# A change to a kernel

A Trainium2 kernel in raw Bass. Each change is traced through the code before it is run; then its result is given, and at the end why.

## The inputs

From the reference program:

~~~python
kernel_name = 'mk_dlrm_tower_d1_rec_r8_7a28a4'
~~~

The reference program's inputs, by name, type and shape:

~~~text
dense_ctx: float32 [512, 16]
ids: int32 [512, 26]
tbl_0: float32 [1250, 32]
tbl_1: float32 [125000, 32]
tbl_2: float32 [125000, 32]
tbl_3: float32 [1250, 32]
tbl_4: float32 [1000, 32]
tbl_5: float32 [1000, 32]
tbl_6: float32 [12500, 32]
tbl_7: float32 [12500, 32]
tbl_8: float32 [1250, 32]
tbl_9: float32 [1250, 32]
tbl_10: float32 [1250, 32]
tbl_11: float32 [1250, 32]
tbl_12: float32 [125000, 32]
tbl_13: float32 [1000, 32]
tbl_14: float32 [125000, 32]
tbl_15: float32 [1000, 32]
tbl_16: float32 [12500, 32]
tbl_17: float32 [12500, 32]
tbl_18: float32 [1250, 32]
tbl_19: float32 [1250, 32]
tbl_20: float32 [125000, 32]
tbl_21: float32 [125000, 32]
tbl_22: float32 [1250, 32]
tbl_23: float32 [125000, 32]
tbl_24: float32 [1000, 32]
tbl_25: float32 [1000, 32]
W_top1: float32 [272, 512]
b_top1: float32 [512]
W_top2: float32 [512, 256]
b_top2: float32 [256]
W_top3: float32 [256, 1]
L0_rec_W1: float32 [128, 26, 26]
L0_rec_b1: float32 [128]
L0_rec_W2: float32 [128, 128, 26]
L0_rec_b2: float32 [128]
~~~

## The kernel

This version passes the check below.

~~~python
from contextlib import ExitStack
import concourse.bass as bass
from concourse import mybir
F32 = mybir.dt.float32
U32 = mybir.dt.uint32
ALU = mybir.AluOpType
ACT = mybir.ActivationFunctionType
def dlrm_cin_tower(nc, dense_ctx, ids, tables, w_top1, b_top1, w_top2, b_top2, w_top3, w1, b1, w2, b2, out):
    P = 128
    BATCH, FIELDS = ids.shape
    K = tables[0].shape[1]
    H1, H2 = w1.shape[0], w2.shape[0]
    DENSE = dense_ctx.shape[1]
    TOP1, TOP2 = w_top2.shape
    TILES = BATCH // P
    QUADS = P // K
    BL = P // QUADS
    C = FIELDS // 2
    ND = C // 2 + 1
    WRAP = ND - 1
    PAIRS = ND * C
    LIN = -(-PAIRS // 32) * 32
    ROWS = LIN + C
    HALF = P // 2
    COLS = FIELDS + 1
    GROUP = 4
    GROUPS = BL // GROUP
    EXT = 2 * C - 1
    CW = 2 * PAIRS + 1
    XG = -(-C // QUADS)
    MID1 = TOP1 // P
    MID2 = TOP2 // P
    CROSS = C * C
    PER_BANK = 512 // P
    assert (P, K, H1, H2) == (128, 32, 128, 128) and FIELDS == 2 * C and C % 2 == 1 and ROWS <= P
    with ExitStack() as ctx:
        def sb(name, shape, dt=F32):
            return ctx.enter_context(nc.sbuf_tensor(name, shape, dt))
        def bank(name):
            return ctx.enter_context(nc.psum_tensor(name, [P, 512], F32))
        def sem(name):
            return ctx.enter_context(nc.semaphore(name))
        ids_sb = sb("ids_sb", [P, TILES, FIELDS], U32)
        rows_sb = sb("rows_sb", [P, TILES, FIELDS * K])
        feat = sb("feat", [P, 2, 2, ROWS + WRAP, BL])
        diag = sb("diag", [P, 2, BL, QUADS, COLS])
        mom_x = sb("mom_x", [ROWS, 2, C + 1, P])
        mom_s = sb("mom_s", [P, C, P])
        mom_l = sb("mom_l", [P, XG, P])
        coef = sb("coef", [P, FIELDS, CW])
        stack = sb("stack", [P, C, 2, HALF])
        coef_x = sb("coef_x", [PAIRS, 2, C, P])
        coef_s = sb("coef_s", [P, C, P])
        startup = feat[:, 1].rearrange("p c r b -> p (c r b)")
        w2_nat = startup[:, 0:H1 * FIELDS].rearrange("h (m l) -> h m l", l=FIELDS)
        w2T = startup[:, H1 * FIELDS:2 * H1 * FIELDS].rearrange("m (l h) -> m l h", l=FIELDS)
        w1_sb = sb("w1_sb", [P, FIELDS, FIELDS])
        w1s = sb("w1s", [P, CW])
        cross = sb("cross", [P, 2, EXT, C])
        cross_l = sb("cross_l", [P, XG * QUADS, 32])
        bsum = sb("bsum", [P, P])
        bsumT = sb("bsumT", [P, P])
        w1T = sb("w1T", [PAIRS, 2, P])
        crossT = sb("crossT", [P, XG, P])
        ident = sb("ident", [P, P])
        bias_in = sb("bias_in", [P, 2])
        bias_z = sb("bias_z", [P, 2])
        dense_sb = sb("dense_sb", [P, TILES, DENSE])
        denseT = sb("denseT", [32, BATCH])
        wt1 = sb("wt1", [P, 2, TOP1])
        wt1d = sb("wt1d", [DENSE + 1, TOP1])
        wt2 = sb("wt2", [P, MID1, TOP2])
        wt3 = sb("wt3", [P, MID2])
        bt2 = sb("bt2", [P, MID2])
        z_sb = sb("z_sb", [P, 2, P])
        h1_sb = sb("h1_sb", [P, MID1 * P])
        h2_sb = sb("h2_sb", [P, MID2, P])
        y_sb = sb("y_sb", [1, BATCH])
        ring = [bank(f"ring{i}") for i in range(4)]
        z_ps = [bank(f"z{n + 1}_ps") for n in range(2)]
        h1_ps = bank("h1_ps")
        h2_ps = bank("h2_ps")
        y_ps = h2_ps[0:1, MID2 * P:(MID2 + 1) * P]
        s_ids = sem("s_ids")
        s_w1 = sem("s_w1")
        s_w2 = sem("s_w2")
        s_dense = sem("s_dense")
        s_top = sem("s_top")
        s_rows = [[sem(f"s_rows{t}{x}") for x in "AB"] for t in range(TILES)]
        s_zero = sem("s_zero")
        s_clear = sem("s_clear")
        s_w1s = sem("s_w1s")
        s_w2T_pe = sem("s_w2T_pe")
        s_w2T = sem("s_w2T")
        s_own_pe = sem("s_own_pe")
        s_own = sem("s_own")
        s_other_pe = sem("s_other_pe")
        s_other = sem("s_other")
        s_bsum = sem("s_bsum")
        s_fold = sem("s_fold")
        s_gap = sem("s_gap")
        s_lin = sem("s_lin")
        s_ct_pe = sem("s_ct_pe")
        s_ct_act = sem("s_ct_act")
        s_ct_dve = sem("s_ct_dve")
        s_dense_pe = sem("s_dense_pe")
        s_denseT = sem("s_denseT")
        s_fieldsT = sem("s_fieldsT")
        s_wrap = sem("s_wrap")
        s_pairs = sem("s_pairs")
        s_diag = sem("s_diag")
        s_mom_pe = sem("s_mom_pe")
        s_mom = sem("s_mom")
        s_z1_pe = sem("s_z1_pe")
        s_z_pe = sem("s_z_pe")
        s_z = sem("s_z")
        s_h1_pe = sem("s_h1_pe")
        s_h1 = sem("s_h1")
        s_h2_pe = sem("s_h2_pe")
        s_h2 = sem("s_h2")
        s_y_pe = sem("s_y_pe")
        s_y = sem("s_y")
        s_out = sem("s_out")
        BANKS_W2T = -(-FIELDS // PER_BANK)
        OWN_PER_BANK = 2
        WARM = 24
        OTHER_PER_BANK = 3
        own_banks = [range(f, min(f + OWN_PER_BANK, FIELDS)) for f in range(0, FIELDS, OWN_PER_BANK)]
        in_turn = [c * C + a for a in range(C) for c in range(2)]
        other_banks = [in_turn[n:n + OTHER_PER_BANK] for n in range(0, FIELDS, OTHER_PER_BANK)]
        flat = lambda ap: ap.rearrange("r l h -> r (l h)")
        turn_banks = []
        for c in range(2):
            for l0 in range(0, C, PER_BANK):
                l1 = min(l0 + PER_BANK, C)
                turn_banks.append(([coef[:, (1 - c) * C + l, c * PAIRS:(c + 1) * PAIRS] for l in range(l0, l1)], PAIRS,
                                   flat(coef_x[:, c, l0:l1, :])))
        turn_banks.append(([w1s[:, c * PAIRS:(c + 1) * PAIRS] for c in range(2)], PAIRS, flat(w1T[:, :, :])))
        turn_banks.append(([cross_l[:, g * QUADS:(g + 1) * QUADS, :].rearrange("m j i -> m (j i)")
                            for g in range(XG)], P, flat(crossT[:, :, :])))
        for l0 in range(0, C, PER_BANK):
            l1 = min(l0 + PER_BANK, C)
            turn_banks.append(([stack[:, l].rearrange("h c r -> h (c r)") for l in range(l0, l1)], P,
                               flat(coef_s[:, l0:l1, :])))
        turn_banks.append(([bsum[:, :]], P, bsumT[:, :]))
        folds = []
        def other_name(d, s):
            down, up = (s, d - s) if s <= d else (C - s, s - d)
            if s <= d:
                names = [(down, 0, d), (up, s, 0)]
            else:
                names = [(up, d, 0), (down, s, d)]
            return sorted(names, key=lambda n: n[0])
        for d in range(HALF // C, ND):
            for s in range(C):
                for i in range(C):
                    if d * C + i < HALF:
                        continue
                    d2, shift, l_shift = next(n for n in other_name(d, s) if n[0] * C + (i + n[1]) % C < HALF)
                    folds.append((d, s, i, d2, (i + shift) % C, (i + l_shift) % C))
        fold_runs = {}
        for d, s, i, d2, i2, l2 in folds:
            src, dst = ((i + s) % C, d * C + i), (l2, d2 * C + i2)
            runs = fold_runs.setdefault((d2, (l2 - i2) % C), {}).setdefault((d, s), [])
            if runs:
                s0, t0, n = runs[-1]
                if src == (s0[0] + n, s0[1] + n) and dst == (t0[0] + n, t0[1] + n):
                    runs[-1] = (s0, t0, n + 1)
                    continue
            runs.append((src, dst, 1))
        fold_rounds = []
        for by_source in fold_runs.values():
            for n, runs in enumerate(by_source.values()):
                if n == len(fold_rounds):
                    fold_rounds.append([])
                fold_rounds[n] += runs
        FOLDS = 1 + len(fold_rounds)
        WHOLE = [(0, 0, COLS), (1, 0, COLS)]
        SPLIT = [(0, 0, C), (0, C, COLS), (1, 0, COLS)]
        passes = [WHOLE] * (TILES - 1) + [SPLIT]
        banks_before = [GROUPS * sum(len(p) for p in passes[:t]) for t in range(TILES + 1)]
        turn_ps = [z_ps[0], z_ps[1], h1_ps, h2_ps]
        EARLY = len(turn_ps)
        turn_ps += [ring[n % 4] for n in range(EARLY, len(turn_banks))]
        on_act = [n < EARLY or n % 2 == 0 for n in range(len(turn_banks))]
        def turned(eng, upto):
            eng.wait_ge(s_ct_act, sum(on_act[:upto]))
            if upto > EARLY + 1:
                eng.wait_ge(s_ct_dve, upto - sum(on_act[:upto]))
        block = ctx.enter_context(nc.Block())
        @block.sync
        def _(sp):
            sp.dma_start(ids_sb[:, :, :], ids.bitcast(U32).rearrange("(t p) f -> p t f", p=P)).then_inc(s_ids, 16)
            sp.dma_start(w1_sb[:, :, :], w1).then_inc(s_w1, 16)
            with nc.allow_non_contiguous_dma(reason="a few hundred biases"):
                sp.dma_start(bias_in[:, 0:1], b1.rearrange("(p a) -> p a", a=1)).then_inc(s_w1, 16)
                sp.dma_start(bias_in[:, 1:2], b2.rearrange("(p a) -> p a", a=1)).then_inc(s_w1, 16)
                sp.dma_start(w2_nat, w2).then_inc(s_w2, 16)
                sp.dma_start(dense_sb[:, :, :], dense_ctx.rearrange("(t p) f -> p t f", p=P)).then_inc(s_dense, 16)
                sp.dma_start(wt1[:, :, :], w_top1[0:2 * P, :].rearrange("(c p) n -> p c n", p=P)).then_inc(s_top, 16)
                sp.dma_start(wt1d[0:DENSE, :], w_top1[2 * P:2 * P + DENSE, :]).then_inc(s_top, 16)
                sp.dma_start(wt1d[DENSE:DENSE + 1, :], b_top1.rearrange("(a n) -> a n", a=1)).then_inc(s_top, 16)
                sp.dma_start(wt2[:, :, :], w_top2.rearrange("(c p) n -> p c n", p=P)).then_inc(s_top, 16)
                sp.dma_start(wt3[:, :], w_top3.rearrange("(c p) a -> p (c a)", p=P)).then_inc(s_top, 16)
                sp.dma_start(bt2[:, :], b_top2.rearrange("(c p) -> p c", p=P)).then_inc(s_top, 16)
            sp.wait_ge(s_y, TILES)
            sp.dma_start(out.rearrange("b a -> a b"), y_sb[:, :]).then_inc(s_out, 16)
            sp.wait_ge(s_out, 16)
        @block.gpsimd
        def _(pool):
            nc.gpsimd.memset(ident[:, :], 0.0).then_inc(s_zero, 1)
            pool.wait_ge(s_zero, 1)
            nc.gpsimd.affine_select(out=ident[:, :], in_=ident[:, :], compare_op=ALU.not_equal, fill=1.0, base=0,
                                    pattern=[[-1, P]], channel_multiplier=1).then_inc(s_zero, 1)
            pool.wait_ge(s_ids, 16)
            for t in range(TILES):
                for f in range(FIELDS):
                    nc.gpsimd.indirect_dma_start(
                        rows_sb[:, t, f * K:(f + 1) * K], None, tables[f],
                        bass.IndirectOffsetOnAxis(ap=ids_sb[:, t, f:f + 1], axis=0)).then_inc(s_rows[t][f // C], 16)
        @block.scalar
        def _(act):
            def copy_diag(t):
                if t <= 1:
                    act.wait_ge(s_clear, 2 * (t + 1))
                if t >= 2:
                    act.wait_ge(s_mom_pe, banks_before[t - 1])
                for c in range(2):
                    act.wait_ge(s_fieldsT, 2 * t + c + 1)
                    for q in range(QUADS):
                        src = feat[q * K:(q + 1) * K, t % 2, c, LIN:ROWS, :]
                        dst = diag[q * K:(q + 1) * K, t % 2, :, q, c * C:(c + 1) * C].rearrange("p b i -> p i b")
                        nc.scalar.copy(dst, src).then_inc(s_diag, 1)
            def copy_moments(t):
                for n in range(len(passes[t]) * GROUPS):
                    (c, c0, c1), g = passes[t][n // GROUPS], n % GROUPS
                    n += banks_before[t]
                    act.wait_ge(s_mom_pe, n + 1)
                    if n == banks_before[t] and t >= 1:
                        act.wait_ge(s_z_pe, t)
                        act.wait_ge(s_lin, 2 * t)
                    src = ring[n % 4][:, 0:GROUP * QUADS * (c1 - c0)].rearrange(
                        "r (b q l) -> r b q l", b=GROUP, q=QUADS)
                    samples = lambda ap: ap.rearrange("r l (q g b) -> r g b q l", q=QUADS, b=GROUP)[:, g]
                    last = None
                    if c0 <= c * C < c1:
                        last = nc.scalar.copy(samples(mom_s[c * HALF:(c + 1) * HALF]),
                                              src[0:HALF, :, :, c * C - c0:(c + 1) * C - c0])
                    if c == 0 and c1 == COLS:
                        last = nc.scalar.copy(samples(mom_x[:, 0]), src[0:ROWS, :, :, C - c0:])
                    if c == 1:
                        nc.scalar.copy(samples(mom_x[:, 1, 0:C]), src[0:ROWS, :, :, 0:C])
                        last = nc.scalar.copy(samples(mom_x[:, 1, C:C + 1]), src[0:ROWS, :, :, FIELDS:COLS])
                    last.then_inc(s_mom, 1)
            def copy_z(t):
                if t >= 1:
                    act.wait_ge(s_h1_pe, MID1 * t)
                for n in range(2):
                    act.wait_ge(s_z1_pe if n == 0 else s_z_pe, t + 1)
                    nc.scalar.activation(z_sb[:, n, :], z_ps[n][:, 0:P], ACT.Identity,
                                         bias=bias_z[:, n:n + 1]).then_inc(s_z, 1)
            def copy_turned(first, end):
                for n in range(first, end):
                    group, rows, dst = turn_banks[n]
                    if on_act[n]:
                        act.wait_ge(s_ct_pe, n + 1)
                        nc.scalar.copy(dst, turn_ps[n][0:rows, 0:len(group) * P]).then_inc(s_ct_act, 1)
            for n in range(BANKS_W2T):
                f0, f1 = n * PER_BANK, min((n + 1) * PER_BANK, FIELDS)
                act.wait_ge(s_w2T_pe, n + 1)
                nc.scalar.copy(w2T[:, f0:f1, :].rearrange("m l h -> m (l h)"),
                               ring[n % 4][:, 0:(f1 - f0) * P]).then_inc(s_w2T, 1)
            for n, fs in enumerate(own_banks):
                act.wait_ge(s_own_pe, n + 1)
                nc.scalar.copy(coef[:, fs[0]:fs[-1] + 1, :].rearrange("h l r -> h (l r)"),
                               ring[n % 4][:, 0:len(fs) * CW]).then_inc(s_own, 1)
            copy_diag(0)
            copy_turned(0, EARLY)
            copy_moments(0)
            copy_turned(EARLY, len(turn_banks))
            for t in range(1, TILES):
                copy_diag(t)
                if t == 1:
                    act.wait_ge(s_w1s, 1)
                copy_z(t - 1)
                copy_moments(t)
            copy_z(TILES - 1)
        @block.vector
        def _(dve):
            def clear_diag(u):
                nc.vector.memset(diag[:, u].rearrange("p b q l -> p (b q l)"), 0.0).then_inc(s_clear, 1)
                dve.wait_ge(s_clear, 2 * u + 1)
                for q in range(QUADS):
                    last = nc.vector.memset(diag[q * K:(q + 1) * K, u, :, q, FIELDS], 1.0)
                last.then_inc(s_clear, 1)
            clear_diag(0)
            dve.wait_ge(s_w1, 48)
            nc.vector.tensor_scalar(bias_z[:, :], bias_in[:, :], float(K), None, ALU.mult).then_inc(s_w1s, 1)
            whole = w1_sb[:, :, :].rearrange("m i j -> m (i j)")
            clique_step = C * (FIELDS + 1)
            def diagonal(i0, j0, n):
                at = whole[:, i0 * FIELDS + j0:].unsqueeze(1)
                return bass.AP(at.tensor, at.offset, [list(at.ap[0]), [clique_step, 2], [FIELDS + 1, n]])
            for d in range(ND):
                for i0, i1 in ((0, C - d), (C - d, C)):
                    if i0 == i1:
                        continue
                    j0 = (i0 + d) % C
                    dst = w1s[:, 0:2 * PAIRS].rearrange("m (c r) -> m c r", c=2)[:, :, d * C + i0:d * C + i1]
                    if d == 0:
                        nc.vector.tensor_copy(dst, diagonal(i0, j0, i1 - i0))
                    else:
                        nc.vector.tensor_tensor(dst, diagonal(i0, j0, i1 - i0), diagonal(j0, i0, i1 - i0), ALU.add)
            nc.vector.tensor_copy(w1s[:, 2 * PAIRS:CW], bias_in[:, 0:1]).then_inc(s_w1s, 1)
            for c in range(2):
                x = slice(c * C, (c + 1) * C)
                y = slice((1 - c) * C, (2 - c) * C)
                nc.vector.tensor_tensor(cross[:, c, WRAP:WRAP + C, :], w1_sb[:, x, y],
                                        w1_sb[:, y, x].rearrange("m j i -> m i j"), ALU.add).then_inc(s_w1s, 1)
            dve.wait_ge(s_w1s, 4)
            for c in range(2):
                nc.vector.tensor_copy(cross[:, c, 0:WRAP, :], cross[:, c, C:C + WRAP, :])
                nc.vector.tensor_copy(cross[:, c, WRAP + C:EXT, :], cross[:, c, WRAP:2 * WRAP, :]).then_inc(s_w1s, 1)
            nc.vector.memset(cross_l[:, :, :], 0.0)
            nc.vector.memset(bsum[:, :], 0.0)
            nc.vector.memset(mom_l[:, :, :], 0.0)
            nc.vector.memset(denseT[:, :], 1.0).then_inc(s_w1s, 1)
            nc.vector.memset(feat[:, 0, :, PAIRS:LIN, :], 0.0).then_inc(s_gap, 1)
            dve.wait_ge(s_w1s, 7)
            nc.vector.tensor_copy(cross_l[:, 0:C, 0:C], cross[:, 0, WRAP:WRAP + C, :].rearrange("m i l -> m l i"))
            clear_diag(1)
            dve.wait_ge(s_dense_pe, 1)
            nc.vector.tensor_copy(denseT[0:DENSE, :], h1_ps[0:DENSE, 0:BATCH]).then_inc(s_denseT, 1)
            def pair_rows(t, c):
                return feat[:, t % 2, c].rearrange("p r b -> p (r b)")
            def fields_of(t, c):
                if t == 1 and c == 0:
                    dve.wait_ge(s_other_pe, len(other_banks))
                    nc.vector.memset(feat[:, 1, :, PAIRS:LIN, :], 0.0).then_inc(s_gap, 1)
                if t >= 2 and c == 0:
                    dve.wait_ge(s_mom_pe, banks_before[t - 1])
                    dve.wait_ge(s_diag, 2 * QUADS * (t - 1))
                f = pair_rows(t, c)
                dve.wait_ge(s_rows[t][c], 16 * C)
                nc.vector.transpose(f[:, LIN * BL:ROWS * BL],
                                    rows_sb[:, t, c * C * K:(c + 1) * C * K]).then_inc(s_fieldsT, 1)
            def products_of(t, c):
                f = pair_rows(t, c)
                dve.wait_ge(s_fieldsT, 2 * t + c + 1)
                nc.vector.tensor_copy(f[:, ROWS * BL:(ROWS + WRAP) * BL],
                                      f[:, LIN * BL:(LIN + WRAP) * BL]).then_inc(s_wrap, 1)
                dve.wait_ge(s_wrap, 2 * t + c + 1)
                one = f[:, LIN * BL:ROWS * BL].unsqueeze(1)
                two = bass.AP(one.tensor, one.offset, [list(one.ap[0]), [BL, ND], [1, C * BL]])
                dst = f[:, 0:PAIRS * BL].rearrange("p (d ib) -> p d ib", d=ND)
                nc.vector.tensor_tensor(dst, one.to_broadcast([P, ND, C * BL]), two, ALU.mult).then_inc(s_pairs, 1)
            def fields(t):
                for c in range(2):
                    fields_of(t, c)
            def products(t):
                for c in range(2):
                    products_of(t, c)
            def copy_lin(t):
                for c in range(2):
                    dve.wait_ge(s_mom, banks_before[t + 1] - GROUPS * (1 - c))
                    if t >= 1 and c == 0:
                        dve.wait_ge(s_z_pe, t)
                    if c == 0:
                        for j in range(QUADS):
                            n = len(range(j, C, QUADS))
                            nc.vector.tensor_copy(mom_l[32 * j:32 * j + C, 0:n, :], mom_x[LIN:ROWS, 0, j:C:QUADS, :])
                    q = 32 * (1 + c)
                    nc.vector.tensor_copy(mom_l[q:q + C, XG - 1, :], mom_x[LIN:ROWS, c, C, :]).then_inc(s_lin, 1)
            def relu1(t):
                for m in range(MID1):
                    dve.wait_ge(s_h1_pe, MID1 * (t + 1))
                    if t >= 1 and m == 0:
                        dve.wait_ge(s_h2_pe, t)
                    nc.vector.tensor_scalar(h1_sb[:, m * P:(m + 1) * P], h1_ps[:, m * P:(m + 1) * P], 0.0, None,
                                            ALU.max).then_inc(s_h1, 1)
            def relu2(t):
                dve.wait_ge(s_h2_pe, t + 1)
                if t >= 1:
                    dve.wait_ge(s_y_pe, t)
                for m in range(MID2):
                    nc.vector.tensor_scalar(h2_sb[:, m, :], h2_ps[:, m * P:(m + 1) * P], bt2[:, m:m + 1], 0.0,
                                            ALU.add, ALU.max).then_inc(s_h2, 1)
            done = 0
            for n, fs in enumerate(other_banks):
                if n == len(other_banks) - 2:
                    fields(0)
                dve.wait_ge(s_other_pe, n + 1)
                if n == 0:
                    dve.wait_ge(s_own, len(own_banks))
                for k, f in enumerate(fs):
                    c, a = divmod(f, C)
                    got = ring[n % 4][:, k * CROSS:(k + 1) * CROSS].rearrange("h (u l) -> h u l", u=C)
                    ls = slice((1 - c) * C, (2 - c) * C)
                    table = coef[:, ls, c * PAIRS:(c + 1) * PAIRS].rearrange("h l r -> h r l")
                    if done >= 2:
                        dve.wait_ge(s_other, done - 1)
                    parts = [(table[:, a:a + C * (ND - 1) + 1:C, :], got[:, WRAP:, :])]
                    down = min(WRAP, a)
                    if down:
                        r0 = (C - 1) * 1 + a
                        parts.append((table[:, r0:r0 + (C - 1) * (down - 1) + 1:C - 1, :],
                                      got[:, WRAP - 1 - (down - 1):WRAP, :][:, ::-1, :]))
                    if down < WRAP:
                        r0 = (C - 1) * (down + 1) + C + a
                        cnt = WRAP - down
                        parts.append((table[:, r0:r0 + (C - 1) * (cnt - 1) + 1:C - 1, :],
                                      got[:, 0:cnt, :][:, ::-1, :]))
                    for dst, src in parts:
                        last = nc.vector.tensor_tensor(dst, dst, src, ALU.add)
                    last.then_inc(s_other, 1)
                    done += 1
            def copy_turned(first, end):
                for n in range(first, end):
                    group, rows, dst = turn_banks[n]
                    if not on_act[n]:
                        dve.wait_ge(s_ct_pe, n + 1)
                        nc.vector.tensor_copy(dst, turn_ps[n][0:rows, 0:len(group) * P]).then_inc(s_ct_dve, 1)
            products(0)
            for c in range(2):
                q = 32 * (1 + c)
                last = nc.vector.tensor_copy(bsum[:, q:q + C], coef[:, c * C:(c + 1) * C, 2 * PAIRS])
            last.then_inc(s_bsum, 1)
            def steps(ap, clique_step, step, n):
                return bass.AP(ap.tensor, ap.offset, [list(ap.ap[0]), [clique_step, 2], [step, n]])
            def fold():
                rows = lambda c: coef[:, c * C:(c + 1) * C, c * PAIRS:c * PAIRS + HALF]
                for c in range(2):
                    last = nc.vector.tensor_copy(stack[:, :, c, :], rows(c))
                last.then_inc(s_fold, 1)
                dve.wait_ge(s_fold, 1)
                for n, runs in enumerate(fold_rounds):
                    if n >= 1:
                        dve.wait_ge(s_fold, n + 1)
                    for (l1, r1), (l2, r2), count in runs:
                        dst = steps(stack[:, l2, 0, r2:], HALF, 2 * HALF + 1, count)
                        src = steps(coef[:, l1, r1:], C * CW + PAIRS, CW + 1, count)
                        last = nc.vector.tensor_tensor(dst, dst, src, ALU.add)
                    last.then_inc(s_fold, 1)
            fold()
            copy_turned(EARLY, len(turn_banks))
            copy_lin(0)
            def finish(t):
                relu1(t)
                relu2(t)
                dve.wait_ge(s_y_pe, t + 1)
                nc.vector.tensor_copy(y_sb[:, t * P:(t + 1) * P], y_ps).then_inc(s_y, 1)
            for t in range(1, TILES):
                if t == TILES - 1:
                    for c in range(2):
                        fields_of(t, c)
                        products_of(t, c)
                else:
                    fields(t)
                    products(t)
                if t == 1:
                    dve.wait_ge(s_top, 96)
                finish(t - 1)
                copy_lin(t)
            finish(TILES - 1)
        @block.tensor
        def _(pe):
            pe.wait_ge(s_zero, 2)
            for n in range(WARM):
                nc.tensor.matmul(z_ps[0][:, 0:P], ident[:, :], ident[:, :], start=True, stop=True)
            pe.wait_ge(s_w2, 16)
            for n in range(BANKS_W2T):
                if n >= 4:
                    pe.wait_ge(s_w2T, n - 3)
                for k, f in enumerate(range(n * PER_BANK, min((n + 1) * PER_BANK, FIELDS))):
                    last = nc.tensor.transpose(ring[n % 4][:, k * P:(k + 1) * P], w2_nat[:, :, f], ident[:, :])
                last.then_inc(s_w2T_pe, 1)
            pe.wait_ge(s_dense, 16)
            for t in range(TILES):
                last = nc.tensor.transpose(h1_ps[0:DENSE, t * P:(t + 1) * P], dense_sb[:, t, :], ident[:, :])
            last.then_inc(s_dense_pe, 1)
            pe.wait_ge(s_w1s, 2)
            for n, fs in enumerate(own_banks):
                pe.wait_ge(s_w2T, min(BANKS_W2T, BANKS_W2T - 2 + n))
                if n >= 4:
                    pe.wait_ge(s_own, n - 3)
                for k, f in enumerate(fs):
                    last = nc.tensor.matmul(ring[n % 4][:, k * CW:(k + 1) * CW], w2T[:, f, :], w1s[:, :],
                                            start=True, stop=True)
                last.then_inc(s_own_pe, 1)
            pe.wait_ge(s_own, len(own_banks))
            pe.wait_ge(s_w1s, 6)
            for n, fs in enumerate(other_banks):
                if n >= 4:
                    pe.wait_ge(s_other, OTHER_PER_BANK * (n - 3))
                for k, f in enumerate(fs):
                    c, a = divmod(f, C)
                    last = nc.tensor.matmul(ring[n % 4][:, k * CROSS:(k + 1) * CROSS], w2T[:, f, :],
                                            cross[:, c, a:a + C, :].rearrange("m x l -> m (x l)"),
                                            start=True, stop=True)
                last.then_inc(s_other_pe, 1)
            pe.wait_ge(s_other, FIELDS)
            def moments(t, between):
                if t <= 1:
                    pe.wait_ge(s_gap, t + 1)
                for n in range(len(passes[t]) * GROUPS):
                    (c, c0, c1), g = passes[t][n // GROUPS], n % GROUPS
                    if n in between:
                        between[n](t - 1)
                    if g == 0:
                        pe.wait_ge(s_diag, QUADS * (2 * t + (1 if c1 == C else 2)))
                        pe.wait_ge(s_pairs, 2 * t + c + 1)
                    if n >= 4 or t >= 1:
                        pe.wait_ge(s_mom, banks_before[t] + n - 3)
                    bank_n = ring[(banks_before[t] + n) % 4]
                    width = QUADS * (c1 - c0)
                    for b in range(GROUP):
                        s = g * GROUP + b
                        out_ap = bank_n[0:ROWS, b * width:(b + 1) * width].rearrange("r (q l) -> r q l", q=QUADS)
                        last = nc.tensor.matmul(out_ap, feat[:, t % 2, c, 0:ROWS, s], diag[:, t % 2, s, :, c0:c1],
                                                start=True, stop=True)
                    last.then_inc(s_mom_pe, 1)
            def contract(t):
                if t >= 1:
                    pe.wait_ge(s_z, 2 * t)
                x_terms = [[(coef_x[:, c, l, :], mom_x[0:PAIRS, c, l, :]) for l in range(C)] for c in range(2)]
                s_terms = [(coef_s[:, l, :], mom_s[:, l, :]) for l in range(C)]
                z1_terms = [(w1T[:, c, :], mom_x[0:PAIRS, c, C, :]) for c in range(2)]
                z1_terms += [(crossT[:, g, :], mom_l[:, g, :]) for g in range(XG)]
                def add(n, terms, start, stop):
                    for k, (w, m) in enumerate(terms):
                        last = nc.tensor.matmul(z_ps[n][:, 0:P], w, m, start=(start and k == 0),
                                                stop=(stop and k == len(terms) - 1))
                    return last
                pe.wait_ge(s_mom, banks_before[t + 1] - GROUPS)
                add(1, x_terms[0], True, False)
                pe.wait_ge(s_mom, banks_before[t + 1])
                add(1, x_terms[1], False, False)
                pe.wait_ge(s_lin, 2 * (t + 1))
                add(0, z1_terms, True, True).then_inc(s_z1_pe, 1)
                add(1, s_terms + [(bsumT[:, :], mom_l[:, XG - 1, :])], False, True).then_inc(s_z_pe, 1)
            def hidden1(t):
                if t == 0:
                    pe.wait_ge(s_top, 96)
                    pe.wait_ge(s_denseT, 1)
                if t >= 1:
                    pe.wait_ge(s_h1, MID1 * t)
                for k in range(3):
                    if k >= 1:
                        pe.wait_ge(s_z, 2 * t + k)
                    for m in range(MID1):
                        w, x = ((wt1d[:, m * P:(m + 1) * P], denseT[0:DENSE + 1, t * P:(t + 1) * P]) if k == 0
                                else (wt1[:, k - 1, m * P:(m + 1) * P], z_sb[:, k - 1, :]))
                        last = nc.tensor.matmul(h1_ps[:, m * P:(m + 1) * P], w, x, start=(k == 0 and m == 0),
                                                stop=(k == 2), skip_group_check=True)
                        if k == 2:
                            last.then_inc(s_h1_pe, 1)
            def hidden2(t):
                if t >= 1:
                    pe.wait_ge(s_y, t)
                for k in range(MID1):
                    pe.wait_ge(s_h1, MID1 * t + k + 1)
                    for m in range(MID2):
                        last = nc.tensor.matmul(h2_ps[:, m * P:(m + 1) * P], wt2[:, k, m * P:(m + 1) * P],
                                                h1_sb[:, k * P:(k + 1) * P], start=(k == 0 and m == 0),
                                                stop=(k == MID1 - 1), skip_group_check=True)
                last.then_inc(s_h2_pe, 1)
            def outputs(t):
                pe.wait_ge(s_h2, MID2 * (t + 1))
                for m in range(MID2):
                    last = nc.tensor.matmul(y_ps, wt3[:, m:m + 1], h2_sb[:, m, :],
                                            start=(m == 0), stop=(m == MID2 - 1))
                last.then_inc(s_y_pe, 1)
            def turn(first, end):
                for n in range(first, end):
                    if n >= EARLY + 4:
                        mine = sum(on_act[:n - 3]) if on_act[n - 4] else n - 3 - sum(on_act[:n - 3])
                        pe.wait_ge(s_ct_act if on_act[n - 4] else s_ct_dve, mine)
                    for k, src in enumerate(turn_banks[n][0]):
                        last = nc.tensor.transpose(turn_ps[n][0:turn_banks[n][1], k * P:(k + 1) * P], src, ident[:, :])
                    last.then_inc(s_ct_pe, 1)
            turn(0, EARLY)
            moments(0, {})
            pe.wait_ge(s_mom, banks_before[1])
            pe.wait_ge(s_bsum, 1)
            pe.wait_ge(s_fold, FOLDS)
            turn(EARLY, len(turn_banks))
            turned(pe, len(turn_banks))
            contract(0)
            for t in range(1, TILES):
                moments(t, {GROUPS // 2: hidden1, GROUPS: hidden2, 3 * GROUPS // 2: outputs})
                contract(t)
            hidden1(TILES - 1)
            hidden2(TILES - 1)
            outputs(TILES - 1)
_TABLES = [f"tbl_{i}" for i in range(26)]
_INS = ["dense_ctx", "ids", *_TABLES, "W_top1", "b_top1", "W_top2", "b_top2", "W_top3",
        "L0_rec_W1", "L0_rec_b1", "L0_rec_W2", "L0_rec_b2"]
def kernel(**inputs):
    import numpy as _np
    import concourse.bacc as _bacc
    from concourse import mybir as _mybir
    from concourse.bass_utils import run_bass_kernel_spmd as _run
    nc = _bacc.Bacc("TRN2", target_bir_lowering=False, num_devices=1)
    arrays, args = {}, {}
    for name in _INS:
        a = _np.ascontiguousarray(inputs[name])
        arrays[f"in_{name}_dram"] = a
        args[name] = nc.dram_tensor(f"in_{name}_dram", a.shape, _mybir.dt.from_np(a.dtype), kind="ExternalInput").ap()
    batch = inputs["ids"].shape[0]
    out = nc.dram_tensor("out_0_dram", (batch, 1), _mybir.dt.float32, kind="ExternalOutput").ap()
    dlrm_cin_tower(nc, args["dense_ctx"], args["ids"], [args[n] for n in _TABLES], args["W_top1"], args["b_top1"],
                   args["W_top2"], args["b_top2"], args["W_top3"], args["L0_rec_W1"], args["L0_rec_b1"],
                   args["L0_rec_W2"], args["L0_rec_b2"], out)
    r = _run(nc, [arrays], core_ids=[0])
    return r.results[0]["out_0_dram"]
~~~

## The check

Each version is built for the chip and then run in the instruction-level simulator with its race detector on. The run must end, and the outputs must be finite and agree with the reference within bounds. A version can fail by a data race, a semaphore race, a deadlock, NaN or inf, wrong values, a read of memory that it has not written, or a refusal by the build. The simulator fills memory that was never written with NaN and refuses most reads of bytes that still belong to an earlier tile.

## Change 1, to the kernel above

~~~diff
--- before.py
+++ after.py
@@ -130,14 +130,14 @@
         other_banks = [in_turn[n:n + OTHER_PER_BANK] for n in range(0, FIELDS, OTHER_PER_BANK)]
         flat = lambda ap: ap.rearrange("r l h -> r (l h)")
         turn_banks = []
+        turn_banks.append(([w1s[:, c * PAIRS:(c + 1) * PAIRS] for c in range(2)], PAIRS, flat(w1T[:, :, :])))
+        turn_banks.append(([cross_l[:, g * QUADS:(g + 1) * QUADS, :].rearrange("m j i -> m (j i)")
+                            for g in range(XG)], P, flat(crossT[:, :, :])))
         for c in range(2):
             for l0 in range(0, C, PER_BANK):
                 l1 = min(l0 + PER_BANK, C)
                 turn_banks.append(([coef[:, (1 - c) * C + l, c * PAIRS:(c + 1) * PAIRS] for l in range(l0, l1)], PAIRS,
                                    flat(coef_x[:, c, l0:l1, :])))
-        turn_banks.append(([w1s[:, c * PAIRS:(c + 1) * PAIRS] for c in range(2)], PAIRS, flat(w1T[:, :, :])))
-        turn_banks.append(([cross_l[:, g * QUADS:(g + 1) * QUADS, :].rearrange("m j i -> m (j i)")
-                            for g in range(XG)], P, flat(crossT[:, :, :])))
         for l0 in range(0, C, PER_BANK):
             l1 = min(l0 + PER_BANK, C)
             turn_banks.append(([stack[:, l].rearrange("h c r -> h (c r)") for l in range(l0, l1)], P,
@@ -175,17 +175,15 @@
                     fold_rounds.append([])
                 fold_rounds[n] += runs
         FOLDS = 1 + len(fold_rounds)
-        WHOLE = [(0, 0, COLS), (1, 0, COLS)]
-        SPLIT = [(0, 0, C), (0, C, COLS), (1, 0, COLS)]
-        passes = [WHOLE] * (TILES - 1) + [SPLIT]
-        banks_before = [GROUPS * sum(len(p) for p in passes[:t]) for t in range(TILES + 1)]
-        turn_ps = [z_ps[0], z_ps[1], h1_ps, h2_ps]
-        EARLY = len(turn_ps)
-        turn_ps += [ring[n % 4] for n in range(EARLY, len(turn_banks))]
-        on_act = [n < EARLY or n % 2 == 0 for n in range(len(turn_banks))]
+        MOM_BANKS = 2 * GROUPS
+        FIRST = 2
+        LATE = len(turn_banks) - 1 - -(-C // PER_BANK)
+        spare = [h1_ps, h2_ps, z_ps[0], z_ps[1]]
+        turn_ps = [spare[n % 4] for n in range(LATE - 4)] + [ring[n % 4] for n in range(len(turn_banks) - LATE + 4)]
+        on_act = [n < LATE or n % 2 == 0 for n in range(len(turn_banks))]
         def turned(eng, upto):
             eng.wait_ge(s_ct_act, sum(on_act[:upto]))
-            if upto > EARLY + 1:
+            if upto > sum(on_act[:upto]):
                 eng.wait_ge(s_ct_dve, upto - sum(on_act[:upto]))
         block = ctx.enter_context(nc.Block())
         @block.sync
@@ -224,7 +222,7 @@
                 if t <= 1:
                     act.wait_ge(s_clear, 2 * (t + 1))
                 if t >= 2:
-                    act.wait_ge(s_mom_pe, banks_before[t - 1])
+                    act.wait_ge(s_mom_pe, MOM_BANKS * (t - 1))
                 for c in range(2):
                     act.wait_ge(s_fieldsT, 2 * t + c + 1)
                     for q in range(QUADS):
@@ -232,26 +230,21 @@
                         dst = diag[q * K:(q + 1) * K, t % 2, :, q, c * C:(c + 1) * C].rearrange("p b i -> p i b")
                         nc.scalar.copy(dst, src).then_inc(s_diag, 1)
             def copy_moments(t):
-                for n in range(len(passes[t]) * GROUPS):
-                    (c, c0, c1), g = passes[t][n // GROUPS], n % GROUPS
-                    n += banks_before[t]
-                    act.wait_ge(s_mom_pe, n + 1)
-                    if n == banks_before[t] and t >= 1:
+                for n in range(MOM_BANKS):
+                    c, g = divmod(n, GROUPS)
+                    act.wait_ge(s_mom_pe, MOM_BANKS * t + n + 1)
+                    if n == 0 and t >= 1:
                         act.wait_ge(s_z_pe, t)
                         act.wait_ge(s_lin, 2 * t)
-                    src = ring[n % 4][:, 0:GROUP * QUADS * (c1 - c0)].rearrange(
-                        "r (b q l) -> r b q l", b=GROUP, q=QUADS)
+                    src = ring[n % 4][:, 0:GROUP * QUADS * COLS].rearrange("r (b q l) -> r b q l", b=GROUP, q=QUADS)
                     samples = lambda ap: ap.rearrange("r l (q g b) -> r g b q l", q=QUADS, b=GROUP)[:, g]
-                    last = None
-                    if c0 <= c * C < c1:
-                        last = nc.scalar.copy(samples(mom_s[c * HALF:(c + 1) * HALF]),
-                                              src[0:HALF, :, :, c * C - c0:(c + 1) * C - c0])
-                    if c == 0 and c1 == COLS:
-                        last = nc.scalar.copy(samples(mom_x[:, 0]), src[0:ROWS, :, :, C - c0:])
-                    if c == 1:
+                    if c == 0:
+                        nc.scalar.copy(samples(mom_x[:, 0]), src[0:ROWS, :, :, C:COLS])
+                    else:
                         nc.scalar.copy(samples(mom_x[:, 1, 0:C]), src[0:ROWS, :, :, 0:C])
-                        last = nc.scalar.copy(samples(mom_x[:, 1, C:C + 1]), src[0:ROWS, :, :, FIELDS:COLS])
-                    last.then_inc(s_mom, 1)
+                        nc.scalar.copy(samples(mom_x[:, 1, C:C + 1]), src[0:ROWS, :, :, FIELDS:COLS])
+                    nc.scalar.copy(samples(mom_s[c * HALF:(c + 1) * HALF]),
+                                   src[0:HALF, :, :, c * C:(c + 1) * C]).then_inc(s_mom, 1)
             def copy_z(t):
                 if t >= 1:
                     act.wait_ge(s_h1_pe, MID1 * t)
@@ -274,10 +267,11 @@
                 act.wait_ge(s_own_pe, n + 1)
                 nc.scalar.copy(coef[:, fs[0]:fs[-1] + 1, :].rearrange("h l r -> h (l r)"),
                                ring[n % 4][:, 0:len(fs) * CW]).then_inc(s_own, 1)
+            copy_turned(0, LATE - 4)
             copy_diag(0)
-            copy_turned(0, EARLY)
+            copy_turned(LATE - 4, LATE)
             copy_moments(0)
-            copy_turned(EARLY, len(turn_banks))
+            copy_turned(LATE, len(turn_banks))
             for t in range(1, TILES):
                 copy_diag(t)
                 if t == 1:
@@ -338,7 +332,7 @@
                     dve.wait_ge(s_other_pe, len(other_banks))
                     nc.vector.memset(feat[:, 1, :, PAIRS:LIN, :], 0.0).then_inc(s_gap, 1)
                 if t >= 2 and c == 0:
-                    dve.wait_ge(s_mom_pe, banks_before[t - 1])
+                    dve.wait_ge(s_mom_pe, MOM_BANKS * (t - 1))
                     dve.wait_ge(s_diag, 2 * QUADS * (t - 1))
                 f = pair_rows(t, c)
                 dve.wait_ge(s_rows[t][c], 16 * C)
@@ -362,7 +356,7 @@
                     products_of(t, c)
             def copy_lin(t):
                 for c in range(2):
-                    dve.wait_ge(s_mom, banks_before[t + 1] - GROUPS * (1 - c))
+                    dve.wait_ge(s_mom, MOM_BANKS * (t + 1) - GROUPS * (1 - c))
                     if t >= 1 and c == 0:
                         dve.wait_ge(s_z_pe, t)
                     if c == 0:
@@ -442,21 +436,16 @@
                         last = nc.vector.tensor_tensor(dst, dst, src, ALU.add)
                     last.then_inc(s_fold, 1)
             fold()
-            copy_turned(EARLY, len(turn_banks))
             copy_lin(0)
+            copy_turned(LATE, len(turn_banks))
             def finish(t):
                 relu1(t)
                 relu2(t)
                 dve.wait_ge(s_y_pe, t + 1)
                 nc.vector.tensor_copy(y_sb[:, t * P:(t + 1) * P], y_ps).then_inc(s_y, 1)
             for t in range(1, TILES):
-                if t == TILES - 1:
-                    for c in range(2):
-                        fields_of(t, c)
-                        products_of(t, c)
-                else:
-                    fields(t)
-                    products(t)
+                fields(t)
+                products(t)
                 if t == 1:
                     dve.wait_ge(s_top, 96)
                 finish(t - 1)
@@ -498,25 +487,33 @@
                                             cross[:, c, a:a + C, :].rearrange("m x l -> m (x l)"),
                                             start=True, stop=True)
                 last.then_inc(s_other_pe, 1)
-            pe.wait_ge(s_other, FIELDS)
+            def turn(first, end):
+                for n in range(first, end):
+                    before = [k for k in range(n) if turn_ps[k] is turn_ps[n]]
+                    if before:
+                        turned(pe, before[-1] + 1)
+                    for k, src in enumerate(turn_banks[n][0]):
+                        last = nc.tensor.transpose(turn_ps[n][0:turn_banks[n][1], k * P:(k + 1) * P], src, ident[:, :])
+                    last.then_inc(s_ct_pe, 1)
             def moments(t, between):
                 if t <= 1:
                     pe.wait_ge(s_gap, t + 1)
-                for n in range(len(passes[t]) * GROUPS):
-                    (c, c0, c1), g = passes[t][n // GROUPS], n % GROUPS
+                pe.wait_ge(s_diag, 2 * QUADS * (t + 1))
+                for n in range(MOM_BANKS):
+                    c, g = divmod(n, GROUPS)
                     if n in between:
                         between[n](t - 1)
                     if g == 0:
-                        pe.wait_ge(s_diag, QUADS * (2 * t + (1 if c1 == C else 2)))
                         pe.wait_ge(s_pairs, 2 * t + c + 1)
-                    if n >= 4 or t >= 1:
-                        pe.wait_ge(s_mom, banks_before[t] + n - 3)
-                    bank_n = ring[(banks_before[t] + n) % 4]
-                    width = QUADS * (c1 - c0)
+                    if t == 0 and n < 4:
+                        turned(pe, LATE - 4 + n + 1)
+                    else:
+                        pe.wait_ge(s_mom, MOM_BANKS * t + n - 3)
                     for b in range(GROUP):
                         s = g * GROUP + b
-                        out_ap = bank_n[0:ROWS, b * width:(b + 1) * width].rearrange("r (q l) -> r q l", q=QUADS)
-                        last = nc.tensor.matmul(out_ap, feat[:, t % 2, c, 0:ROWS, s], diag[:, t % 2, s, :, c0:c1],
+                        last = nc.tensor.matmul(ring[n % 4][0:ROWS, b * QUADS * COLS:(b + 1) * QUADS * COLS],
+                                                feat[:, t % 2, c, 0:ROWS, s],
+                                                diag[:, t % 2, s].rearrange("p q l -> p (q l)"),
                                                 start=True, stop=True)
                     last.then_inc(s_mom_pe, 1)
             def contract(t):
@@ -531,12 +528,17 @@
                         last = nc.tensor.matmul(z_ps[n][:, 0:P], w, m, start=(start and k == 0),
                                                 stop=(stop and k == len(terms) - 1))
                     return last
-                pe.wait_ge(s_mom, banks_before[t + 1] - GROUPS)
+                pe.wait_ge(s_mom, MOM_BANKS * (t + 1) - GROUPS)
                 add(1, x_terms[0], True, False)
-                pe.wait_ge(s_mom, banks_before[t + 1])
+                pe.wait_ge(s_mom, MOM_BANKS * (t + 1))
                 add(1, x_terms[1], False, False)
                 pe.wait_ge(s_lin, 2 * (t + 1))
                 add(0, z1_terms, True, True).then_inc(s_z1_pe, 1)
+                if t == 0:
+                    pe.wait_ge(s_bsum, 1)
+                    pe.wait_ge(s_fold, FOLDS)
+                    turn(LATE, len(turn_banks))
+                    turned(pe, len(turn_banks))
                 add(1, s_terms + [(bsumT[:, :], mom_l[:, XG - 1, :])], False, True).then_inc(s_z_pe, 1)
             def hidden1(t):
                 if t == 0:
@@ -570,21 +572,11 @@
                     last = nc.tensor.matmul(y_ps, wt3[:, m:m + 1], h2_sb[:, m, :],
                                             start=(m == 0), stop=(m == MID2 - 1))
                 last.then_inc(s_y_pe, 1)
-            def turn(first, end):
-                for n in range(first, end):
-                    if n >= EARLY + 4:
-                        mine = sum(on_act[:n - 3]) if on_act[n - 4] else n - 3 - sum(on_act[:n - 3])
-                        pe.wait_ge(s_ct_act if on_act[n - 4] else s_ct_dve, mine)
-                    for k, src in enumerate(turn_banks[n][0]):
-                        last = nc.tensor.transpose(turn_ps[n][0:turn_banks[n][1], k * P:(k + 1) * P], src, ident[:, :])
-                    last.then_inc(s_ct_pe, 1)
-            turn(0, EARLY)
+            pe.wait_ge(s_denseT, 1)
+            turn(0, FIRST)
+            pe.wait_ge(s_other, FIELDS)
+            turn(FIRST, LATE)
             moments(0, {})
-            pe.wait_ge(s_mom, banks_before[1])
-            pe.wait_ge(s_bsum, 1)
-            pe.wait_ge(s_fold, FOLDS)
-            turn(EARLY, len(turn_banks))
-            turned(pe, len(turn_banks))
             contract(0)
             for t in range(1, TILES):
                 moments(t, {GROUPS // 2: hidden1, GROUPS: hidden2, 3 * GROUPS // 2: outputs})
~~~

### Trace

1. The diff in order.
- `turn_banks`: w1T and crossT move to the front.
- Constants: `WHOLE`/`SPLIT`/`banks_before`/`EARLY` become `MOM_BANKS`, `FIRST`, `LATE` and a new `turn_ps`/`on_act`; `turned` has a new condition.
- ACT `copy_diag`: wait on `s_mom_pe`.
- ACT `copy_moments`: unsplit passes from the ring into `mom_x`, `mom_s`.
- ACT order: turned copies on both sides of `copy_diag(0)`.
- DVE: waits in `fields_of` and `copy_lin`; `copy_lin(0)` before `copy_turned(LATE, ..)`; the last tile is unsplit.
- PE: `turn` moves and waits through `turned`; `moments` is unsplit with new ring waits.
- PE `contract`: late turns inside, with the `s_bsum` and `s_fold` waits. The main order changes.

2. Numbers. FIELDS=26, C=13, ND=7, PAIRS=91, LIN=96, ROWS=109, COLS=27, GROUPS=8, XG=4, CW=183, MOM_BANKS=16. The turn banks are 0 w1T, 1 crossT, 2-5 coef_x c=0, 6-9 coef_x c=1, 10-13 stack, 14 bsum: 15 in all. LATE = 15-1-4 = 10. `turn_ps` has 6 spares (h1, h2, z0, z1, h1, h2), then 9 ring entries: 6→ring0, 7→1, 8→2, 9→3, 10→0, 11→1, 12→2, 13→3, 14→0. ACT takes 0-10, 12, 14; DVE takes 11, 13. The list lengths agree.

3. Leftover names. `banks_before`, `passes` and `EARLY` occurred in `copy_diag`, `copy_moments`, `fields_of`, `copy_lin`, `moments`, `contract`, `turn`, `turned`, the constants and the main orders of ACT, DVE and PE; each is replaced. `turn` is now defined before `contract`, and `fields_of` stays in use through `fields`.

4. Does turn 0 overwrite h1_ps while DVE reads the dense transposes? PE has `pe.wait_ge(s_denseT, 1)` first, and that increment sits on the `tensor_copy` reading `h1_ps[0:DENSE, 0:BATCH]`. Its source `w1s[:, 0:182]` was covered by `s_w1s >= 2`. No conflict.

5. Turn 1 reads `cross_l`, now before `pe.wait_ge(s_other, FIELDS)`. The copy `nc.vector.tensor_copy(cross_l[:, 0:C, 0:C], ...)` has no increment, so which wait orders it? DVE issues it, then `clear_diag(1)`, then the denseT copy that increments `s_denseT`. The Trainium skill's PSUM page calls the VectorE queue strict FIFO, and its VectorE page says the next op does not start until the pipe empties, apart from a next op that is not held. Between the cross_l copy and the denseT copy lie a large memset of diag, `dve.wait_ge(s_clear, 3)` on that memset's completion, and four more memsets. The cross_l writes therefore complete ahead of the `s_denseT` increment. The zero memset of `cross_l` is earlier still, followed by `s_w1s` 7. Closed by `pe.wait_ge(s_denseT, 1)`.

6. Turns 2-9. `pe.wait_ge(s_other, FIELDS)` comes first, so `coef` is final and the ring banks of `other_banks` are drained.
- Turn 2 goes to z0, touched only by the PE warm matmuls; turn 3 goes to z1, fresh.
- Turn 4: h1 was used by 0, so `turned(pe, 1)`. Turn 5: `turned(pe, 2)`.
- Turns 6-9 find `before` empty on ring0-3, where `s_other` 26 closes the gap.

ACT copies 0-5, then diag 0, then 6-9. ACT stopping in `copy_turned(0, 6)` depends on PE, which depends on `s_other`, which DVE reaches through `fields(0)` and the gathers. Nothing there depends on ACT beyond `s_w2T` and `s_own`, already done, and turned copies 0 and 1, which ACT issues before 4 and 5, so no cycle.

7. `moments(0)`. For n=0..3, `turned(pe, 7..10)` waits for `s_ct_act` 7..10, the exact copy that read ring n. For n=4 the wait is `s_mom >= 1`, for n=15 it is 12. For t=1, n=0 it is 16-3 = 13: moment bank 12 in ring0 drained. `16t+n` mod 4 equals n mod 4, so ACT's `ring[n % 4]` agrees. Output width is 4*27 = 108 columns; b=3 ends at 432 of 512. `s_diag` is awaited at 8(t+1) before either clique, stricter than before; ACT's own `s_clear` wait carries the diag clears with it.

8. `copy_moments` shapes. c=0: `src[..., 13:27]` is 14 columns into `mom_x[:, 0]` of 14 slots. c=1: 13 columns, then column 26. `mom_s` takes 0:13 and 13:26 into partitions 0-63 and 64-127. Partitions 0-108 of the ring were written. The increment is on the last copy of each bank, so all reads of the bank precede it.

9. Late turns. `contract(0)` waits for `s_mom` 8, then 16, before `turn(LATE, ..)`. So every moment bank is drained, although `turn` itself only checks turns 6-9 for rings 0-3. Turn 14 on ring0 finds `before[-1]` = 10, so `turned(11)` waits for `s_ct_act` 11; 11 > 11 is false, correct, since ring0's last reader is ACT. `turned(pe, 15)` waits for act 13 and dve 2. It precedes `coef_s`/`bsumT` and also `moments(1)`, which reuses the ring, and `hidden1(0)`, which reuses h1.

10. Was a wait on coef_x, w1T and crossT lost, since `turned(all)` no longer precedes `contract(0)`? `moments(0)` n=3 waited for `s_ct_act >= 10`, covering all ten tables and ACT's reads of z0 and z1. Nothing is unordered.

11. Accumulation. The `z_ps[1]` group stays open while transposes run into ring banks and the `z_ps[0]` group starts. The Trainium skill's PSUM page limits `first_mm` clearing to the output's own 2 KiB bank, and these are separate banks. The partial sum survives; the last part uses `start=False`.

12. Deadlock between the three around `contract(0)`. DVE: fold, `copy_lin(0)` (needs `s_mom` 8 and 16, supplied by ACT from PE moments that do not need fold), then copies 11 and 13. PE: `s_lin` 2, fold, turns 10-14. ACT: moments 0, then copies 10, 12, 14. PE turn 14 needs only copy 10. DVE's `copy_lin` comes before its turned copies, matching PE waiting for `s_lin` before turning. The opposite order would lock; this one drains.

13. Later tiles. t=1: DVE runs both fields and both products, then `finish(0)`. PE needs `s_diag` 16, from ACT `copy_diag(1)`, before copy_z. Hidden1 enters at n=4, hidden2 at 8, outputs at 12. ACT overwrites `mom_x`/`mom_s` only after `s_z_pe >= t`, incremented on the last matmul of the contraction, and `s_lin >= 2t`. `copy_lin(t)` waits for `s_z_pe` before changing `mom_l`. t=2: `fields_of` waits `s_mom_pe` 16 and `s_diag` 8, the previous users of slot 0. The last tile is the same with 16 banks.

14. Weighing. The riskiest new access is turn 1's early read of `cross_l`, closed by `s_denseT` on a later VectorE instruction behind the `s_clear` wait. Next is the ring reuse by late turns, closed by `pe.wait_ge(s_mom, MOM_BANKS * (t + 1))`. Shapes, counts and wait order all agree, so the forecast is a pass.

Verdict before the run: it passes the check (chance of passing: 92 in 100).

### Result

The version passed the check.

## Why change 1 passed

A near version deadlocked:

~~~text
DeadlockException: Deadlock detected!
simulate(): machine quiescent with 44 timeline(s) still parked — deadlock:
  core 0 I-1007: parked on SemWait { wait: SyncWait { sync_type: semaphore, id: 126, ant_name: Some("s_ct_pe"), wait_mode: sem_ge_imm, wait_value: Some(12), wait_reg: None }, receive_overhead_ns: 7 }
  core 0 I-1444: parked on SemWait { wait: SyncWait { sync_type: semaphore, id: 125, ant_name: Some("s_lin"), wait_mode: sem_ge_imm, wait_value: Some(2), wait_reg: None }, receive_overhead_ns: 29 }
[cut]
~~~

From that version to this one (the hunks that bear on the fault; 7 others are left out):

~~~diff
--- before.py
+++ after.py
@@ -443,6 +437,6 @@
                     last.then_inc(s_fold, 1)
             fold()
+            copy_lin(0)
             copy_turned(LATE, len(turn_banks))
-            copy_lin(0)
             def finish(t):
                 relu1(t)
~~~

The easiest place to break was the order of DVE and PE around tile 0. In `contract(0)`, PE now passes `pe.wait_ge(s_lin, 2 * (t + 1))`, value 2, before `turn(LATE, len(turn_banks))`. The two `s_lin` increments come from DVE's `copy_lin(0)`. The first late bank that DVE copies is 11, since 10 is on ACT, and its `dve.wait_ge(s_ct_pe, n + 1)` needs 12. PE has given only 10 by then.

The passing version issues `copy_lin(0)` before `copy_turned(LATE, len(turn_banks))`. `copy_lin(0)` needs only `s_mom` 8 and 16, which the moments supply without a late turn, so the chain drains.

The near version has those two DVE lines the other way round. Its message prints exactly the two waits: `s_ct_pe` at 12 and `s_lin` at 2. The message does not name the engines. The code places the first on DVE and the second on PE, each needing what the other issues later.

The kernel before the change also copied turned banks before `copy_lin(0)`. It was safe there because PE ran `turn(EARLY, len(turn_banks))` before `contract(0)`. The rule comes from the code: each engine runs its block in program order, so a wait must not need an increment that sits behind a wait on itself.

On a chip. No chip run of this version is shown, and a pass in the simulator leaves that open.

The trace in hindsight. The forecast was right, and step 12 decided it: it set `copy_lin` before the turned copies against PE's `s_lin` wait and said the opposite order would lock, which the near run shows. Step 7 is partly false: it calls the `s_diag` wait of 8(t+1) "stricter than before". For an unsplit tile the old wait was QUADS*(2t+2), the same 8(t+1); only the first pass of the split last tile waited for less, 4(2t+1). The pass settles, for the simulator, the early `cross_l` read of step 5 and the late ring reuse of step 9.

To carry over. When a change moves a PE stage behind a wait on another engine's increment, check on that engine whether the increment is issued before its own wait for the moved stage, taking the first index it really handles.
